# A change to a kernel

A Trainium2 kernel in raw Bass. Each change is traced through the code before it is run; then its result is given, and at the end why.

## The inputs

From the reference program:

~~~python
kernel_name = 'mk_gps_d1_gnn_r8_2c2934'
~~~

The reference program's inputs, by name, type and shape:

~~~text
x: float32 [1250, 1024]
src: int32 [40000]
dst: int32 [40000]
edge_type_8: int32 [40000]
L0_gnn_weight: float32 [8, 1024, 1024]
L0_gnn_root: float32 [1024, 1024]
L0_gnn_bias: float32 [1024]
L0_gnn_w_gate: float32 [2048, 1024]
L0_gnn_b_gate: float32 [1024]
L0_mix_Wq: float32 [1024, 1024]
L0_mix_Wk: float32 [1024, 1024]
L0_mix_Wv: float32 [1024, 1024]
L0_mix_Wg: float32 [1024, 1024]
L0_mix_bg: float32 [1024]
L0_mix_Wo: float32 [1024, 1024]
L0_ffn_W_f: float32 [1024, 2048]
L0_ffn_b_f: float32 [1024]
L0_ffn_W_i: float32 [1024, 2048]
L0_ffn_b_i: float32 [1024]
L0_ffn_W_o: float32 [1024, 2048]
L0_ffn_b_o: float32 [1024]
L0_ffn_W_c: float32 [1024, 2048]
L0_ffn_b_c: float32 [1024]
~~~

## The kernel

This version passes the check below. Parts that the changes do not touch are left out, as marked.

~~~python
from contextlib import ExitStack
import concourse.bass as bass
from concourse import mybir
F32 = mybir.dt.float32
F32R = mybir.dt.float32r
BF16 = mybir.dt.bfloat16
I16 = mybir.dt.int16
I32 = mybir.dt.int32
ALU = mybir.AluOpType
ACT = mybir.ActivationFunctionType
AX = mybir.AxisListType
N = 1250
D = 1024
E = 40000
R = 8
T = 10
K = D // 128
H = 512
HEAD = 64
PAIRS = D // (2 * HEAD)
# ... lines 21 to 32 stand in the diff
COLS = COL0[T]
ROW = 2 * WIDE + 2
HALF_R = R // 2
# ... lines 36 to 45 left out
Y_, R_, V_, K_, X_, G_, Q_, O_, C_, I_, T_, F_ = range(12)
# ... lines 47 to 89 left out
def up(size):
    return (size + 31) // 32 * 32
class Tally:
    def __init__(self, sem):
        self.sem, self.n = sem, 0
    def inc(self, instruction):
        self.n += 1
        instruction.then_inc(self.sem, 1)
    def wait(self, engine):
        engine.wait_ge(self.sem, self.n)
def build(nc, x, src, dst, edge_type, weight, root, bias, w_gate, b_gate, Wq, Wk, Wv, Wg, bg, Wo,
          W_iT, b_i, W_oT, b_o, W_cT, b_c, out):
    with ExitStack() as ctx:
        def sem(name):
            return ctx.enter_context(nc.semaphore(name))
        def dram(name, shape, dt=F32):
            return nc.dram_tensor(name, shape, dt).ap()
# ... lines 107 to 114 left out
        u_d = dram("u_d", [T * 128, D])
        th_d = dram("th_d", [N, D])
        base_d = dram("base_d", [N, D])
# ... lines 118 to 123 stand in the diff
            return slice(t * 128, t * 128 + width(t))
        def half(h):
            return slice(h * H, (h + 1) * H)
        top = [up(nc.sbuf_base)]
        def at(offset, name, shape, dt=F32):
            return nc.alloc_sbuf_tensor_at(name, shape, dt, offset=offset)
        def put(name, shape, dt=F32):
            size = {F32: 4, F32R: 4, I32: 4, BF16: 2}[dt]
            for n in shape[1:]:
                size *= n
            a = at(top[0], name, shape, dt)
            top[0] += up(size)
# ... lines 136 to 142 stand in the diff
        meta = put("meta", [128, 8], I32)
        caps = put("caps", [128, T])
        bad = put("bad", [128, 8])
# ... lines 146 to 148 left out
        ones_all = put("ones_all", [128, 128])
# ... lines 150 to 157 left out
        M = top[0]
        end = nc.sbuf_usable_end
        xr = at(M, "xr", [128, 2, D])
        xnb = at(M + 8192, "xnb", [128, 2, D])
        wx_at = M + 16384
# ... lines 163 to 208 stand in the diff
        kv = at(M + 8192, "kv", [128, PAIRS, 128])
        odd = at(M + 16384, "odd", [128, D])
# ... lines 211 to 217 left out
        x_edge = at(M + 25088, "x_edge", [128, 3], I32)
        x_part = at(M + 25120, "x_part", [128, 2], I32)
# ... lines 220 to 225 stand in the diff
        o1 = at(M + 32288, "o1", [128, 2, 4, GROUPS[0][1]])
        assert M + 32288 + 32 * GROUPS[0][1] <= end
        cring = at(M, "cring", [128, 3, 3, H])
        A = at(M + 18432, "A", [128, T, H])
# ... lines 230 to 235 left out
        acc = ctx.enter_context(nc.psum_tensor("acc", [128, 3, H], F32))
        agg = ctx.enter_context(nc.psum_tensor("agg", [128, 2, H], F32))
        tp = ctx.enter_context(nc.psum_tensor("tp", [128, 2, H], F32))
        misc = ctx.enter_context(nc.psum_tensor("misc", [128, H], F32))
# ... lines 240 to 245 left out
        bias_in, const = sem("bias_in"), sem("const")
        dve_step, pool_step = sem("dve_step"), sem("pool_step")
        x_in = [sem(f"x_in{i}") for i in range(2)]
        xn_st = [sem(f"xn_st{i}") for i in range(2)]
# ... lines 250 to 260 stand in the diff
        edge_in = [sem(f"edge_in{h}") for h in range(2)]
        bad_made, bad_mm, meta_done, zeroed = (sem(n) for n in ("bad_made", "bad_mm", "meta_done", "zeroed"))
# ... lines 263 to 265 left out
        x_in_edge = [sem(f"x_in_edge{i}") for i in range(3)]
# ... lines 267 to 272 stand in the diff
            sem(n) for n in ("neg", "expd", "kv_zero", "kv_done", "kv_sb", "ks_done"))
# ... lines 274 to 356 left out
        def _(sp):
# ... lines 358 to 376 left out
            def store_unit(q):
# ... lines 378 to 387 left out
                if kind == G_:
                    c0, w = GROUPS[i // 4]
                    first = h * H + (i % 4) * 128
                    to, of = g_d[first:first + 128, c0:c0 + w], res[:, q % 3, 0:w]
                elif kind == Y_:
                    first_row = r % HALF_R * N + i * 128
                    to = y_d[r // HALF_R][first_row:first_row + width(i), half(h)]
                    of = res[0:width(i), q % 3, :]
                else:
                    to = {R_: ur_d, V_: v_d, X_: zx_d, O_: base_d, C_: x1_d, F_: out}[kind][rows(i), half(h)]
                    of = res[0:width(i), q % 3, :]
                sp.dma_start(to, of).then_inc(res_st[q % 3], 16)
# ... lines 400 to 405 left out
            def store_codes():
                sp.wait_ge(edges_made, 1)
                sp.wait_ge(tail_made, 1)
# ... lines 409 to 415 stand in the diff
                    sp.dma_start(key_d[h, :].rearrange("(p t) -> p t", p=128), key[:, h, :]).then_inc(key_st, 16)
            def load_keys():
                sp.wait_ge(key_st, 32)
                sp.wait_ge(held_made, 1)
                for h in range(2):
                    sp.dma_start(keyrow[:, h, :], key_d[h, :].rearrange("(o n) -> o n", o=1)
                                 .to_broadcast([128, T * 128])).then_inc(keys_in, 16)
# ... lines 423 to 483 left out
            def general_sums():
                for i in range(2):
                    sp.wait_ge(u_st[i], 16 * (T // 2))
                sp.sem_inc(x_done, 16)
# ... lines 488 to 493 stand in the diff
                        with sp.Fori(0, EC) as c:
                            sp.wait_ge(x_go, t * EC + c + 1)
                            for i, a in enumerate((dst, src, edge_type)):
# ... lines 497 to 499 left out
                        sp.wait_ge(x_go, t * EC + (EC + 1))
                        sp.dma_start(u_d[bass.ds(t * EP, EP), :], U[0][0:EP, :]).then_inc(x_done, 16)
                    sp.wait_ge(x_done, 16 * (T + 1))
                sp.sem_inc(sums_over, 1)
# ... lines 504 to 531 left out
            for q in range(UNITS + 1):
# ... lines 533 to 545 left out
                if q < UNITS:
# ... lines 547 to 552 left out
                    if kind == K_ and i < T - 1:
# ... lines 554 to 566 stand in the diff
                        load_g(0, 0)
# ... lines 568 to 596 left out
                if q:
# ... lines 598 to 606 stand in the diff
            for i in range(2):
                sp.wait_ge(xn_st[i], 16 * (T // 2))
                sp.wait_ge(xs_st[i], 16 * (T // 2))
                sp.wait_ge(th_st[i], 16 * (T // 2))
        @block.tensor
        def _(pe):
# ... lines 613 to 616 left out
            def turn_x(t):
                pe.wait_ge(ln_done, t + 1)
# ... lines 619 to 638 stand in the diff
                q = place(K_, h, t)
# ... lines 640 to 646 left out
                for m in range(4):
# ... lines 648 to 650 left out
                    mm = nc.tensor.matmul(tp[:, 0, 2 * m:2 * m + 2], rows_k[:, m * 128:(m + 1) * 128], ones2[0:w, :],
# ... lines 652 to 681 left out
            def beside(q, k):
                s, i = UNIT[q]
# ... lines 684 to 694 stand in the diff
                if q and k == 5 and KIND[q - 1] == Q_:
# ... lines 696 to 699 left out
                    turn_x1(x1_turn(q))
# ... lines 701 to 706 stand in the diff
                            for h in range(2):
                                mm = nc.tensor.matmul(agg[0:EP, h, :], x_oh[0:EP, 0:EP], part[0:EP, half(h)],
                                                      start=start, stop=not start)
                        mm.then_inc(x_mm, 1)
            pe.wait_ge(const, 3)
# ... lines 712 to 867 left out
        def _(dve):
            step = Tally(dve_step)
            def chain(instruction):
                step.inc(instruction)
                step.wait(dve)
# ... lines 873 to 889 left out
            def ln_x(t):
# ... lines 891 to 894 left out
                step.wait(dve)
                chain(nc.vector.bn_aggr(stats[0:w, 12:14], stats[0:w, 0:12]))
                inverse_sqrt(stats[0:w, 13:14], stats[0:w, 14:15], stats[0:w, 0:1])
                if t >= 2:
                    dve.wait_ge(xn_st[t % 2], 16 * (t // 2))
                    dve.wait_ge(xs_made, t - 1)
# ... lines 901 to 984 stand in the diff
                dve.wait_ge(keys_in, 32)
                chain(nc.vector.tensor_scalar(above[:, :], keyrow[:, h, :], key[:, h, t:t + 1], None, ALU.is_gt))
                chain(nc.vector.tensor_reduce(rank[:, h, t:t + 1], above[:, :], AX.X, ALU.add))
            def ranks_whole(h):
                nc.vector.tensor_copy(slot[:, h, :], rank[:, h, :]).then_inc(ranked, 1)
            def top_of(h, t):
                a = held[:, h, t, :]
                for i in range(WIDE // 8):
                    chain(nc.vector.max(top_codes[:, h, t, 8 * i:8 * i + 8], a))
# ... lines 994 to 1000 stand in the diff
                chain(nc.vector.tensor_scalar(whole[:, :, :], whole[:, :, :], 7, None, ALU.arith_shift_right))
                chain(nc.vector.tensor_copy(source[:, :, :], whole[:, :, :]))
                chain(nc.vector.tensor_scalar(weigh[:, :, :], top, 0.0, float(NOBODY), ALU.is_lt, ALU.mult))
                step.inc(nc.vector.scalar_tensor_tensor(rows_of[:, :, :, 0], source[:, :, :], float(-h * HALF_R * N),
                                                        weigh[:, :, :], ALU.add, ALU.add))
                edge_of = float((h * HALF_R + 1) * N)
                chain(nc.vector.tensor_scalar(relation[:, :, :], source[:, :, :], edge_of, None, ALU.is_ge))
                for r in range(2, HALF_R):
# ... lines 1009 to 1024 stand in the diff
                dve.sem_inc(tabled, 1)
            def columns_over():
# ... lines 1027 to 1035 stand in the diff
            def add_edges(j):
                h, t, c = STEPS[j]
# ... lines 1038 to 1049 left out
                to = odd[:, :] if c % 2 else u[:, :]
# ... lines 1051 to 1055 left out
                if c < 2:
                    nc.vector.tensor_scalar(to, g, scale, None, ALU.mult).then_inc(u_acc, 1)
                elif c < COLS_OF[t]:
                    nc.vector.scalar_tensor_tensor(to, g, scale, to, ALU.mult, ALU.add).then_inc(u_acc, 1)
                else:
                    nc.vector.tensor_tensor(to, g, to, ALU.add).then_inc(u_acc, 1)
                if j in SUMMED:
                    dve.wait_ge(u_acc, added(j))
                    nc.vector.tensor_tensor(u[:, :], u[:, :], odd[:, :], ALU.add).then_inc(u_acc, 1)
            def general_sums():
                dve.wait_ge(meta_done, 1)
                for i in range(2):
# ... lines 1068 to 1073 stand in the diff
                            i = t * EC + c
                            for e in x_in_edge:
                                dve.wait_ge(e, i * 16 + 16)
                            nc.vector.tensor_tensor(x_sum[0:EP, 0:1], x_edge[0:EP, 0:1],
                                                    keybase[0:EP, bass.ds(t, 1)], ALU.subtract).then_inc(x_tab, 1)
                            nc.vector.scalar_tensor_tensor(x_idx[0:EP, 0:1], x_edge[0:EP, 2:3], float(N),
                                                           x_edge[0:EP, 1:2], ALU.mult, ALU.add).then_inc(x_tab, 1)
                            nc.vector.tensor_scalar(x_part[0:EP, 0:1], x_edge[0:EP, 0:1], 127, None, ALU.bitwise_and
                                                    ).then_inc(x_tab, 1)
                            nc.vector.tensor_scalar(x_part[0:EP, 1:2], x_edge[0:EP, 0:1], 7, None,
                                                    ALU.logical_shift_right).then_inc(x_tab, 1)
# ... lines 1085 to 1216 left out
            def make_out(q):
# ... lines 1218 to 1224 left out
                nc.vector.tensor_tensor(a, a, fx[0:w, n % 3, :], ALU.add).then_inc(out_made, 1)
# ... lines 1226 to 1228 left out
            lo_w(0)
            lo_turned(0, x_hi, 1, x_lo)
# ... lines 1231 to 1237 stand in the diff
                for k in range(K):
                    if q and k == 0:
# ... lines 1240 to 1253 left out
                        continue
                    if k == 4 and q < 18 and q % 2 == 1:
# ... lines 1256 to 1284 stand in the diff
                    if q == place(V_, 0, 5) and k == 0:
                        for i in range(2):
                            dve.wait_ge(xn_st[i], 16 * (T // 2))
# ... lines 1288 to 1311 left out
        def _(pool):
            step = Tally(pool_step)
            def chain(instruction):
                step.inc(instruction)
                step.wait(pool)
            def rows_sum(t):
                pool.wait_ge(ln_done, t + 1)
# ... lines 1319 to 1331 stand in the diff
                    runs[:, t, i * RUN:(i + 1) * RUN], None, code_d,
                    bass.IndirectOffsetOnAxis(ap=run_row[:, i, t:t + 1], axis=0),
                    bounds_check=RUN_ROWS - 1, oob_is_err=False).then_inc(runs_in, 16)
            def send_rows(h, t):
                pool.indirect_dma_start(
                    slot_d[h], bass.IndirectOffsetOnAxis(ap=slot[:, h, t:t + 1], axis=0),
                    table[:, h, t, :], None).then_inc(sent[h], 16)
            def gather(j):
# ... lines 1340 to 1342 left out
                if c < COLS_OF[t]:
                    a, index, top = y_d[h], edge[:, h, COL0[t] + c, 0:1], HALF_R * N
                else:
                    a, index, top = (ua_d, ur_d)[c - COLS_OF[t]], whose[:, 1, t, 0:1], N
                pool.indirect_dma_start(
                    ring[:, j % RING, :], None, a, bass.IndirectOffsetOnAxis(ap=index, axis=0),
                    bounds_check=top - 1, oob_is_err=False).then_inc(raw_in[j % RING], 16)
            def send_sums(h, t):
                pool.indirect_dma_start(
                    u_d if h else ua_d, bass.IndirectOffsetOnAxis(ap=whose[:, h, t, 0:1], axis=0),
# ... lines 1353 to 1361 stand in the diff
                        pool.indirect_dma_start(
                            x_inv[0:EP, 0:1], None, inv_d, bass.IndirectOffsetOnAxis(ap=x_idx[0:EP, 1:2], axis=0),
                            bounds_check=128 * B - 1, oob_is_err=False).then_inc(x_scale, 16)
                        for h in range(2):
                            if h:
                                pool.wait_ge(x_rows[0], i * 16 + 16)
                                pool.sem_inc(x_pass_pool, 1)
# ... lines 1369 to 1373 left out
            nc.gpsimd.iota(iota[:, :], pattern=[[1, 128]], base=0, channel_multiplier=0,
                           allow_small_or_imprecise_dtypes=True).then_inc(const, 1)
            nc.gpsimd.memset(ones2[:, :], 1.0).then_inc(const, 1)
            step.wait(pool)
            nc.gpsimd.affine_select(out=ident[:, :], in_=ident[:, :], pattern=[[-1, 128]], base=0,
                                    channel_multiplier=1, compare_op=ALU.not_equal, fill=1.0).then_inc(const, 1)
# ... lines 1380 to 1382 left out
            step.inc(nc.gpsimd.iota(keybase[:, :], pattern=[[EP, T]], base=0, channel_multiplier=0,
                                    allow_small_or_imprecise_dtypes=True))
            step.inc(nc.gpsimd.iota(nodes[:, :], pattern=[[128, T]], base=0, channel_multiplier=1))
            step.inc(nc.gpsimd.iota(turned_key[:, :], pattern=[[-128, T]], base=2047, channel_multiplier=-1,
# ... lines 1387 to 1409 stand in the diff
                pool.wait_ge(ranked, h + 1)
# ... lines 1411 to 1478 left out
~~~

## The check

Each version is built for the chip and then run in the instruction-level simulator with its race detector on. The run must end, and the outputs must be finite and agree with the reference within bounds. A version can fail by a data race, a semaphore race, a deadlock, NaN or inf, wrong values, a read of memory that it has not written, or a refusal by the build. The simulator fills memory that was never written with NaN and refuses most reads of bytes that still belong to an earlier tile. The race detector takes semaphore waits and drains, with what follows from them, as order. Queue order serves between TensorE's matmuls and transposes, except in the row-tile case below; on another engine it does not order a compute instruction's write after an earlier compute instruction's read, whatever the distance. It also counts as data races, when nothing orders them, two engines on one PSUM bank and 32-partition quadrant, reads included; two matmuls from different row tiles of one tiling mode into one bank and quadrant; and two Pool instructions in which different Q7 cores both read or both write the same 16 partitions, the cores being counted from each operand's start partition. A wait on an engine's compute instruction covers its earlier compute instructions. Most reads of SBUF or PSUM bytes last written under another tensor's name are refused, padding included.

## Change 1, to the kernel above

~~~diff
--- before.py
+++ after.py
@@ -21,12 +21,12 @@
 GRAN = 4
 LN_EPS = 1e-5
 EP, EC = 125, 320
-CB = 8
-COUNTS = EC // CB
 B = R * T
+CODES = R * N
 NOBODY = 1 << 20
 RUN = 64
-RUN_ROWS = E // RUN + 2
+RUN_ROWS = E // RUN + 1
+SAMPLES = E // RUN
 COLS_OF = [40, 23, 21, 19, 18, 17, 16, 15, 14, 12]
 WIDE = COLS_OF[0]
 COL0 = [sum(COLS_OF[:t]) for t in range(T + 1)]
@@ -118,6 +118,7 @@
         x1_d = dram("x1_d", [N, D])
         inv_d = dram("inv_d", [128 * B, 1])
         code_d = dram("code_d", [RUN_ROWS, RUN])
+        sample_d = dram("sample_d", [SAMPLES])
         key_d = dram("key_d", [2, T * 128])
         slot_d = [dram(f"slot_d{h}", [T * 128, ROW], I32) for h in range(2)]
         def rows(t):
@@ -136,7 +137,6 @@
             return a
         ident = put("ident", [128, 128])
         iota = put("iota", [128, 128])
-        inv = put("inv", [128, B])
         stats = put("stats", [128, 16])
         x1_stats = put("x1_stats", [128, T, 12])
         x1_scale = put("x1_scale", [128, 2, 8])
@@ -163,46 +163,40 @@
         wx = at(wx_at, "wx", [128, 3, 2, H])
         e_at = wx_at + 12288
         raw_edges = at(e_at, "raw_edges", [128, 4, EC], I32)
-        cells = at(e_at + 5120, "cells", [128, 2, EC], I32)
-        bucket = at(e_at + 7680, "bucket", [128, EC])
-        node = at(e_at + 8960, "node", [128, EC])
-        b80 = at(e_at + 10240, "b80", [128, EC])
-        code = at(e_at + 11520, "code", [128, EC])
-        tmp = at(e_at + 12800, "tmp", [128, EC])
-        falls = at(e_at + 14080, "falls", [128, EC])
-        tail = at(e_at + 15360, "tail", [128, 1])
-        assert e_at + 15392 <= end
-        oh_node = at(wx_at, "oh_node", [128, 2, CB, 128], BF16)
-        oh_bucket = at(wx_at + 4096, "oh_bucket", [128, 2, CB, B], BF16)
-        before = at(wx_at + 6656, "before", [128, 128])
-        assert wx_at + 7168 <= e_at
+        code = at(e_at + 5120, "code", [128, EC])
+        tmp = at(e_at + 6400, "tmp", [128, EC])
+        falls = at(e_at + 7680, "falls", [128, EC])
+        tail = at(e_at + 8960, "tail", [128, 1])
+        samples = at(e_at + 8992, "samples", [128, EC // RUN])
+        assert e_at + 9024 <= end
+        odd_places = at(wx_at + 11264, "odd_places", [128, 2 * RUN])
+        next_places = at(wx_at + 11776, "next_places", [128, 2 * RUN])
         nodes = at(M + 44448, "nodes", [128, T], I32)
-        turned_key = at(M + 44512, "turned_key", [128, T])
-        cnt = at(M + 44576, "cnt", [128, 2, T])
-        deg = at(M + 44672, "deg", [128, T])
+        node_code = at(M + 44512, "node_code", [128, T])
+        turned_key = at(M + 44576, "turned_key", [128, T])
+        cnt = at(M + 44640, "cnt", [128, 2, T])
         key = at(M + 44736, "key", [128, 2, T])
         rank = at(M + 44832, "rank", [128, 2, T])
         slot = at(M + 44928, "slot", [128, 2, T], I32)
-        first = at(M + 45024, "first", [128, T])
+        below_n = at(M + 45024, "below_n", [128, T])
         run_row = at(M + 45088, "run_row", [128, 2, T], I32)
-        run_off = at(M + 45184, "run_off", [128, T])
-        most = at(M + 45248, "most", [128, T])
-        assert M + 45312 <= end and M + 40960 + up(16 * COLS) + 32 * T <= M + 44448
+        most = at(M + 45184, "most", [128, T])
+        assert M + 45248 <= end and M + 40960 + up(16 * COLS) + 32 * T <= M + 44448
         runs = at(M, "runs", [128, T, 2 * RUN])
         held = at(M + 5120, "held", [128, 2, T, 2 * RUN])
-        dist = at(M + 15360, "dist", [128, T, 2 * RUN])
-        inside = at(M + 20480, "inside", [128, T, 2 * RUN])
-        made = at(M + 25600, "made", [128, T, 2 * RUN])
+        within = at(M + 15360, "within", [128, 2, T, 2 * RUN])
+        sample_row = at(M + 5120, "sample_row", [128, SAMPLES])
+        below = at(M + 7680, "below", [128, SAMPLES])
         keyrow = at(M + 15360, "keyrow", [128, 2, T * 128])
         above = at(M + 25600, "above", [128, T * 128])
         top_codes = at(M + 30720, "top_codes", [128, 2, T, WIDE])
         table = at(M + 33920, "table", [128, 2, T, ROW], I32)
-        p_at = M + 15360
-        whole = at(p_at, "whole", [128, T, WIDE], I32)
-        source = at(p_at + 1600, "source", [128, T, WIDE])
-        relation = at(p_at + 3200, "relation", [128, T, WIDE])
-        weigh = at(p_at + 4800, "weigh", [128, T, WIDE])
-        part_w = at(p_at + 6400, "part_w", [128, T, WIDE])
+        relation = at(M, "relation", [128, T, WIDE])
+        weigh = at(M + 1600, "weigh", [128, T, WIDE])
+        source = at(M + 3200, "source", [128, T, WIDE])
+        whole = at(M + 4800, "whole", [128, T, WIDE], I32)
+        of_r = at(M + 3200, "of_r", [128, HALF_R, T, WIDE])
+        inv = at(M + 9600, "inv", [128, HALF_R, T])
         assert M + 33920 + 80 * ROW <= M + 40960
         vld = at(M, "vld", [128, 2, H])
         U = [at(M + 4096, "U0", [128, D]), at(M + 12288, "U1", [128, D])]
@@ -220,6 +214,9 @@
         x_sum = at(M + 25152, "x_sum", [128, 3])
         x_idx = at(M + 25184, "x_idx", [128, 3], I32)
         x_inv = at(M + 25216, "x_inv", [128, 1])
+        x_cnt = at(M + 25248, "x_cnt", [128, B])
+        x_node = at(M + 25568, "x_node", [128, 128], BF16)
+        x_bucket = at(M + 25824, "x_bucket", [128, B], BF16)
         KS = at(M, "KS", [128, PAIRS, 128])
         rden = at(M + 4096, "rden", [128, 2, GROUPS[0][1]])
         o0 = at(M + 12288, "o0", [128, 4, N])
@@ -250,11 +247,9 @@
         xs_st = [sem(f"xs_st{i}") for i in range(2)]
         ln_done, xs_made, x_turned, x_hi, x_lo = (
             sem(n) for n in ("ln_done", "xs_made", "x_turned", "x_hi", "x_lo"))
-        edges_in, cells_made, edges_made, tail_made, codes_st, bg_in = (
-            sem(n) for n in ("edges_in", "cells_made", "edges_made", "tail_made", "codes_st", "bg_in"))
-        sum_const, cnt_oh, cnt_mm, inv_done, inv_st, deg_made, run_mm, run_made, runs_in = (
-            sem(n) for n in ("sum_const", "cnt_oh", "cnt_mm", "inv_done", "inv_st", "deg_made", "run_mm", "run_made",
-                             "runs_in"))
+        edges_in, edges_made, tail_made, codes_st, samples_in, bg_in = (
+            sem(n) for n in ("edges_in", "edges_made", "tail_made", "codes_st", "samples_in", "bg_in"))
+        place_const, run_made, runs_in = sem("place_const"), sem("run_made"), sem("runs_in")
         key_made, key_st, keys_in, ranked, held_made, tabled = (
             sem(n) for n in ("key_made", "key_st", "keys_in", "ranked", "held_made", "tabled"))
         sent = [sem(f"sent{h}") for h in range(2)]
@@ -267,6 +262,9 @@
         x_rows = [sem(f"x_rows{h}") for h in range(2)]
         x_uin, x_tab, x_scale, x_ghi, x_glo, x_mm, x_go, x_done = (
             sem(n) for n in ("x_uin", "x_tab", "x_scale", "x_ghi", "x_glo", "x_mm", "x_go", "x_done"))
+        xc_in = [sem(f"xc_in{i}") for i in range(2)]
+        xc_tab, xc_oh, xc_mm, xc_go, xc_inv, xc_st = (
+            sem(n) for n in ("xc_tab", "xc_oh", "xc_mm", "xc_go", "xc_inv", "xc_st"))
         x_pass_dve, x_pass_pool, x_pass_sp = sem("x_pass_dve"), sem("x_pass_pool"), sem("x_pass_sp")
         v_in = [sem(f"v_in{i}") for i in range(2)]
         neg, expd, kv_zero, kv_done, kv_sb, ks_done = (
@@ -409,7 +407,15 @@
                 sp.dma_start(code_d[0:E // RUN, :].rearrange("a b -> (a b)").rearrange("(p c) -> p c", p=EP),
                              code[0:EP, :]).then_inc(codes_st, 16)
                 sp.dma_start(code_d[E // RUN:RUN_ROWS, :].rearrange("a b -> (a b)").rearrange("(p c) -> p c", c=1),
-                             tail[:, :]).then_inc(codes_st, 16)
+                             tail[0:RUN, :]).then_inc(codes_st, 16)
+                sp.dma_start(sample_d.rearrange("(p c) -> p c", p=EP), samples[0:EP, :]).then_inc(codes_st, 16)
+            def load_samples():
+                sp.wait_ge(codes_st, 48)
+                for i in range(2):
+                    sp.wait_ge(xn_st[i], 16 * (T // 2))
+                    sp.wait_ge(xs_st[i], 16 * (T // 2))
+                sp.dma_start(sample_row[:, :], sample_d.rearrange("(o n) -> o n", o=1).to_broadcast([128, SAMPLES])
+                             ).then_inc(samples_in, 16)
             def store_keys():
                 sp.wait_ge(key_made, 1)
                 for h in range(2):
@@ -488,6 +494,14 @@
                 sp.wait_ge(meta_done, 1)
                 general = sp.value_load(meta[0:1, 0:1], min_val=0, max_val=1)
                 with sp.If(general > 0):
+                    with sp.Fori(0, EC) as c:
+                        sp.wait_ge(xc_go, c + 1)
+                        for i, a in enumerate((dst, edge_type)):
+                            sp.dma_start(x_edge[0:EP, 2 * i:2 * i + 1],
+                                         a[bass.ds(c * EP, EP)].rearrange("(p o) -> p o", o=1)).then_inc(xc_in[i], 16)
+                    sp.wait_ge(xc_inv, 1)
+                    sp.dma_start(inv_d.rearrange("(n b) o -> n (b o)", b=B), x_cnt[:, :]).then_inc(xc_st, 16)
+                    sp.wait_ge(xc_st, 16)
                     with sp.Fori(0, T) as t:
                         sp.wait_ge(x_done, t * 16 + 16)
                         sp.dma_start(U[0][0:EP, :], ur_d[bass.ds(t * EP, EP), :]).then_inc(x_uin, 16)
@@ -554,13 +568,15 @@
                         load_v(h, i + 1)
                     if q == 20:
                         store_codes()
-                    if q == 43:
+                    if q == 21:
+                        load_samples()
+                    if q == 41:
                         store_keys()
-                    if q == 47:
+                    if q == 42:
                         load_keys()
-                    if q == 63:
+                    if q == 61:
                         load_edges(0)
-                    if q == 69:
+                    if q == 76:
                         load_edges(1)
                     if q == place(Q_, 0, 0):
                         general_sums()
@@ -598,9 +614,6 @@
                     store_unit(q - 1)
                     if KIND[q - 1] == C_ and STAGE[UNIT[q - 1][0]][2] == 0:
                         store_x1(UNIT[q - 1][1])
-                if q == 63:
-                    sp.wait_ge(inv_done, 2)
-                    sp.dma_start(inv_d.rearrange("(n b) o -> n (b o)", b=B), inv[:, :]).then_inc(inv_st, 16)
             for i in range(3):
                 sp.wait_ge(res_st[i], 16 * max(stores_to(q) for q in range(i, UNITS, 3)))
             sp.wait_ge(x1_st, 16 * T)
@@ -619,20 +632,8 @@
                 if t:
                     pe.wait_ge(x_lo, t)
                 turn_rows(lambda k: xnb[0:width(t), t % 2, k * 128:(k + 1) * 128], width(t)).then_inc(x_turned, 1)
-            def count_step(n):
-                pe.wait_ge(cnt_oh, 2 * (n + 1))
-                for j in range(CB):
-                    mm = nc.tensor.matmul(misc[:, 0:B], oh_node[0:EP, n % 2, j, :], oh_bucket[0:EP, n % 2, j, :],
-                                          start=(n == 0 and j == 0), stop=(n == COUNTS - 1 and j == CB - 1))
-                mm.then_inc(cnt_mm, 1)
-            def run_starts():
-                pe.wait_ge(deg_made, 1)
-                pe.wait_ge(inv_done, 1)
-                pe.wait_ge(sum_const, 2)
+            def any_bad():
                 pe.wait_ge(const, 4)
-                nc.tensor.matmul(misc[:, 128:128 + T], before[:, :], deg[:, :], start=True, stop=True)
-                nc.tensor.matmul(misc[:, 256:256 + T], ones_all[:, :], deg[:, :], start=True, stop=True).then_inc(run_mm, 1)
-            def any_bad():
                 pe.wait_ge(bad_made, 1)
                 nc.tensor.matmul(misc[:, 0:2], ones_all[:, :], bad[:, 6:8], start=True, stop=True).then_inc(bad_mm, 1)
             def kv_tile(h, t):
@@ -684,11 +685,7 @@
                 kind, _, h = STAGE[s]
                 if q < 18 and q % 2 == 1 and k == 2:
                     turn_x((q + 1) // 2)
-                if k in (1, 5) and 0 <= 2 * q + k // 5 - 41 < COUNTS:
-                    count_step(2 * q + k // 5 - 41)
-                if q == 42 and k == 2:
-                    run_starts()
-                if q == 76 and k == 2:
+                if q == 79 and k == 2:
                     any_bad()
                 if q and k == 6 and KIND[q - 1] == K_:
                     kv_tile(STAGE[UNIT[q - 1][0]][2], UNIT[q - 1][1])
@@ -701,6 +698,10 @@
             def general_sums():
                 general = pe.value_load(meta[0:1, 0:1], min_val=0, max_val=1)
                 with pe.If(general > 0):
+                    with pe.Fori(0, EC) as c:
+                        pe.wait_ge(xc_oh, c * 2 + 2)
+                        nc.tensor.matmul(agg[:, 0, 0:B], x_node[0:EP, :], x_bucket[0:EP, :], start=True, stop=True
+                                         ).then_inc(xc_mm, 1)
                     with pe.Fori(0, T * EC) as i:
                         pe.wait_ge(x_glo, i + 1)
                         for part, start in ((x_big, True), (x_raw, False)):
@@ -901,84 +902,50 @@
                     dve.wait_ge(x_turned, t - 1)
                 nc.vector.tensor_scalar(xnb[0:w, t % 2, :], xr[0:w, t % 2, :], stats[0:w, 12:13], stats[0:w, 14:15],
                                         ALU.subtract, ALU.mult).then_inc(ln_done, 1)
-            def edge_cells():
+            def edge_order():
                 dve.wait_ge(edges_in, 96)
-                dst_i = raw_edges[0:EP, 1, :]
-                step.inc(nc.vector.tensor_scalar(cells[0:EP, 0, :], dst_i, 7, None, ALU.logical_shift_right))
-                chain(nc.vector.tensor_scalar(cells[0:EP, 1, :], dst_i, 127, None, ALU.bitwise_and))
-                nc.vector.tensor_copy(bucket[0:EP, :], cells[0:EP, 0, :]).then_inc(cells_made, 1)
-                nc.vector.tensor_copy(node[0:EP, :], cells[0:EP, 1, :]).then_inc(cells_made, 1)
                 step.inc(nc.vector.memset(bad[:, :], 0.0))
-                chain(nc.vector.tensor_tensor(falls[0:EP, :], raw_edges[0:EP, 3, :], dst_i, ALU.is_gt))
+                chain(nc.vector.tensor_tensor(falls[0:EP, :], raw_edges[0:EP, 3, :], raw_edges[0:EP, 1, :], ALU.is_gt))
                 step.inc(nc.vector.tensor_reduce(bad[0:EP, 0:1], falls[0:EP, :], AX.X, ALU.max))
-            def count_step(n):
-                if n == 0:
-                    dve.wait_ge(edges_made, 1)
-                    dve.wait_ge(cells_made, 2)
-                if n >= 2:
-                    dve.wait_ge(cnt_mm, n - 1)
-                for out_oh, value, wide in ((oh_node, node, 128), (oh_bucket, b80, B)):
-                    nc.vector.tensor_tensor(
-                        out_oh[0:EP, n % 2, :, :],
-                        value[0:EP, n * CB:(n + 1) * CB].unsqueeze(2).to_broadcast([EP, CB, wide]),
-                        iota[0:EP, 0:wide].unsqueeze(1).to_broadcast([EP, CB, wide]), ALU.is_equal).then_inc(cnt_oh, 1)
-            def in_degrees():
-                dve.wait_ge(cnt_mm, COUNTS)
-                counts = misc[:, 0:B].rearrange("p (r t) -> p t r", t=T)
-                for h in range(2):
-                    step.inc(nc.vector.tensor_reduce(cnt[:, h, :], counts[:, :, h * HALF_R:(h + 1) * HALF_R], AX.X,
-                                                     ALU.add))
-                step.wait(dve)
-                nc.vector.tensor_tensor(deg[:, :], cnt[:, 0, :], cnt[:, 1, :], ALU.add).then_inc(deg_made, 1)
-                nc.vector.tensor_scalar(inv[:, :], misc[:, 0:B], 1.0, None, ALU.max).then_inc(inv_done, 1)
-                dve.wait_ge(const, 4)
-                chain(nc.vector.tensor_scalar(key[:, :, :], cnt[:, :, :], 4095.0, 2048.0, ALU.min, ALU.mult))
+            def count_below(t):
+                if t == 0:
+                    dve.wait_ge(samples_in, 16)
+                    dve.wait_ge(const, 4)
+                chain(nc.vector.tensor_scalar(below[:, :], sample_row[:, :], node_code[:, t:t + 1], None, ALU.is_lt))
+                chain(nc.vector.tensor_reduce(below_n[:, t:t + 1], below[:, :], AX.X, ALU.add))
+            def run_places():
+                chain(nc.vector.tensor_scalar(most[:, :], below_n[:, :], 1.0, 1.0, ALU.max, ALU.subtract))
+                nc.vector.tensor_copy(run_row[:, 0, :], most[:, :]).then_inc(run_made, 1)
+                nc.vector.tensor_copy(run_row[:, 1, :], below_n[:, :]).then_inc(run_made, 1)
+                dve.wait_ge(run_made, 2)
+                chain(nc.vector.tensor_scalar(run_row[:, 1, :], most[:, :], 1.0, None, ALU.add))
+                dve.sem_inc(run_made, 1)
+            def across(a):
+                return a.unsqueeze(2).to_broadcast([128, T, 2 * RUN])
+            def everywhere(a):
+                return a.unsqueeze(1).to_broadcast([128, T, 2 * RUN])
+            def run_codes():
+                dve.wait_ge(runs_in, 16 * 2 * T)
+                chain(nc.vector.tensor_tensor(runs[:, :, :], runs[:, :, :], across(node_code[:, :]), ALU.subtract))
+            def run_half(h):
+                lowest, beyond = float(h * HALF_R * N), float((h + 1) * HALF_R * N)
+                chain(nc.vector.tensor_scalar(within[:, h, :, :], runs[:, :, :], lowest, None, ALU.is_ge))
+                chain(nc.vector.scalar_tensor_tensor(within[:, h, :, :], runs[:, :, :], beyond, within[:, h, :, :],
+                                                     ALU.is_lt, ALU.mult))
+                step.inc(nc.vector.tensor_reduce(bad[:, 1 + h:2 + h], within[:, h, :, 2 * RUN - 1], AX.X, ALU.max))
+                chain(nc.vector.tensor_reduce(cnt[:, h, :], within[:, h, :, :], AX.X, ALU.add))
+            def run_keys():
+                chain(nc.vector.tensor_scalar(key[:, :, :], cnt[:, :, :], 2048.0, None, ALU.mult))
                 nc.vector.tensor_tensor(key[:, :, :], key[:, :, :],
                                         turned_key[:, :].unsqueeze(1).to_broadcast([128, 2, T]), ALU.add
                                         ).then_inc(key_made, 1)
-                dve.wait_ge(inv_done, 1)
-                nc.vector.reciprocal(inv[:, :], inv[:, :]).then_inc(inv_done, 1)
-                dve.wait_ge(deg_made, 1)
-                chain(nc.vector.tensor_reduce(most[:, 0:1], deg[:, :], AX.X, ALU.max))
-                step.inc(nc.vector.tensor_scalar(bad[:, 1:2], most[:, 0:1], float(RUN), None, ALU.subtract))
-            def run_places():
-                dve.wait_ge(run_mm, 1)
-                within, total = misc[:, 128:128 + T], misc[:, 256:256 + T]
-                chain(nc.vector.tensor_tensor_scan(first[:, :], total, deg[:, :], 0.0, ALU.add, ALU.bypass))
-                chain(nc.vector.tensor_tensor(first[:, :], first[:, :], total, ALU.subtract))
-                chain(nc.vector.tensor_tensor(first[:, :], first[:, :], within, ALU.add))
-                chain(nc.vector.tensor_copy(slot[:, 0, :], first[:, :]))
-                nc.vector.tensor_scalar(run_row[:, 0, :], slot[:, 0, :], 6, None, ALU.logical_shift_right
-                                        ).then_inc(run_made, 1)
-                step.inc(nc.vector.tensor_scalar(slot[:, 1, :], slot[:, 0, :], RUN - 1, None, ALU.bitwise_and))
-                dve.wait_ge(run_made, 1)
-                nc.vector.tensor_scalar(run_row[:, 1, :], run_row[:, 0, :], 1.0, None, ALU.add).then_inc(run_made, 1)
-                step.wait(dve)
-                chain(nc.vector.tensor_copy(run_off[:, :], slot[:, 1, :]))
-            def across(a):
-                return a.unsqueeze(2).to_broadcast([128, T, 2 * RUN])
-            def places():
-                return iota[:, :].unsqueeze(1).to_broadcast([128, T, 2 * RUN])
-            def run_inside():
-                for i in range(2):
-                    dve.wait_ge(xn_st[i], 16 * (T // 2))
-                    dve.wait_ge(xs_st[i], 16 * (T // 2))
-                chain(nc.vector.tensor_tensor(dist[:, :, :], places(), across(run_off[:, :]), ALU.subtract))
-                chain(nc.vector.tensor_tensor(inside[:, :, :], dist[:, :, :], across(deg[:, :]), ALU.is_lt))
-                chain(nc.vector.scalar_tensor_tensor(inside[:, :, :], dist[:, :, :], 0.0, inside[:, :, :], ALU.is_ge,
-                                                     ALU.mult))
-            def run_keys():
-                dve.wait_ge(runs_in, 16 * 2 * T)
-                chain(nc.vector.scalar_tensor_tensor(made[:, :, :], runs[:, :, :], float(2 * RUN), places(), ALU.mult,
-                                                     ALU.add))
-                chain(nc.vector.tensor_tensor(made[:, :, :], made[:, :, :], places(), ALU.add))
-                chain(nc.vector.tensor_scalar(made[:, :, :], made[:, :, :], 1.0, None, ALU.add))
-            def run_half(h):
-                chain(nc.vector.scalar_tensor_tensor(held[:, h, :, :], runs[:, :, :], float(HALF_R * N),
-                                                     inside[:, :, :], ALU.is_ge if h else ALU.is_lt, ALU.mult))
-                chain(nc.vector.tensor_tensor(held[:, h, :, :], held[:, h, :, :], made[:, :, :], ALU.mult))
-                chain(nc.vector.tensor_tensor(held[:, h, :, :], held[:, h, :, :], places(), ALU.subtract))
-                chain(nc.vector.tensor_scalar(held[:, h, :, :], held[:, h, :, :], -1.0, None, ALU.add))
+                dve.wait_ge(place_const, 2)
+                chain(nc.vector.scalar_tensor_tensor(runs[:, :, :], runs[:, :, :], float(2 * RUN),
+                                                     everywhere(odd_places[:, :]), ALU.mult, ALU.add))
+            def hold_half(h):
+                chain(nc.vector.tensor_tensor(held[:, h, :, :], within[:, h, :, :], runs[:, :, :], ALU.mult))
+                chain(nc.vector.tensor_tensor(held[:, h, :, :], held[:, h, :, :], everywhere(next_places[:, :]),
+                                              ALU.subtract))
                 if h == 1:
                     dve.sem_inc(held_made, 1)
             def rank_tile(h, t):
@@ -994,7 +961,7 @@
                     if i + 1 < WIDE // 8:
                         chain(nc.vector.match_replace(a, top_codes[:, h, t, 8 * i:8 * i + 8], a, -1e6))
             def tables(h):
-                dve.wait_ge(codes_st, 32)
+                dve.wait_ge(codes_st, 48)
                 top = top_codes[:, h, :, :]
                 rows_of = table[:, h, :, 0:2 * WIDE].rearrange("p t (c e) -> p t c e", e=2)
                 chain(nc.vector.tensor_copy(whole[:, :, :], top))
@@ -1009,16 +976,28 @@
                     chain(nc.vector.scalar_tensor_tensor(relation[:, :, :], source[:, :, :],
                                                          float((h * HALF_R + r) * N), relation[:, :, :], ALU.is_ge,
                                                          ALU.add))
+                chain(nc.vector.tensor_scalar(weigh[:, :, :], top, 0.0, None, ALU.is_ge))
+            def tables_weights(h):
+                top = top_codes[:, h, :, :]
+                rows_of = table[:, h, :, 0:2 * WIDE].rearrange("p t (c e) -> p t c e", e=2)
                 for r in range(HALF_R):
-                    to = part_w if r else weigh
-                    n = (h * HALF_R + r) * T
-                    chain(nc.vector.scalar_tensor_tensor(
-                        to[:, :, :], relation[:, :, :], float(r),
-                        inv[:, n:n + T].unsqueeze(2).to_broadcast([128, T, WIDE]), ALU.is_equal, ALU.mult))
-                    if r:
-                        chain(nc.vector.tensor_tensor(weigh[:, :, :], weigh[:, :, :], part_w[:, :, :], ALU.add))
-                step.inc(nc.vector.scalar_tensor_tensor(rows_of[:, :, :, 1].bitcast(F32), top, 0.0, weigh[:, :, :],
-                                                        ALU.is_ge, ALU.mult))
+                    step.inc(nc.vector.scalar_tensor_tensor(of_r[:, r, :, :], relation[:, :, :], float(r),
+                                                            weigh[:, :, :], ALU.is_equal, ALU.mult))
+                step.wait(dve)
+                for r in range(HALF_R):
+                    step.inc(nc.vector.tensor_reduce(inv[:, r, :], of_r[:, r, :, :], AX.X, ALU.add))
+                step.wait(dve)
+                chain(nc.vector.tensor_scalar(inv[:, :, :], inv[:, :, :], 1.0, None, ALU.max))
+                chain(nc.vector.reciprocal(inv[:, :, :], inv[:, :, :]))
+                for r in range(HALF_R):
+                    step.inc(nc.vector.tensor_tensor(of_r[:, r, :, :], of_r[:, r, :, :],
+                                                     inv[:, r, :].unsqueeze(2).to_broadcast([128, T, WIDE]), ALU.mult))
+                step.wait(dve)
+                for r in (0, 2):
+                    step.inc(nc.vector.tensor_tensor(of_r[:, r, :, :], of_r[:, r, :, :], of_r[:, r + 1, :, :], ALU.add))
+                step.wait(dve)
+                step.inc(nc.vector.tensor_tensor(rows_of[:, :, :, 1].bitcast(F32), of_r[:, 0, :, :], of_r[:, 2, :, :],
+                                                 ALU.add))
                 step.inc(nc.vector.tensor_copy(table[:, h, :, 2 * WIDE], nodes[:, :]))
                 step.inc(nc.vector.tensor_copy(table[:, h, :, 2 * WIDE + 1].bitcast(F32), cnt[:, h, :]))
                 step.wait(dve)
@@ -1027,9 +1006,9 @@
                 for h in range(2):
                     dve.wait_ge(edge_in[h], 16 * (T + 1))
                     chain(nc.vector.tensor_tensor(most[:, :], whose[:, h, :, 1].bitcast(F32), caps[:, :], ALU.subtract))
-                    chain(nc.vector.tensor_reduce(bad[:, 2 + h:3 + h], most[:, :], AX.X, ALU.max))
-                chain(nc.vector.tensor_reduce(bad[:, 4:5], bad[:, 0:4], AX.X, ALU.max))
-                nc.vector.tensor_scalar(bad[:, 6:7], bad[:, 4:5], 0.0, None, ALU.is_gt).then_inc(bad_made, 1)
+                    chain(nc.vector.tensor_reduce(bad[:, 3 + h:4 + h], most[:, :], AX.X, ALU.max))
+                chain(nc.vector.tensor_reduce(bad[:, 5:6], bad[:, 0:5], AX.X, ALU.max))
+                nc.vector.tensor_scalar(bad[:, 6:7], bad[:, 5:6], 0.0, None, ALU.is_gt).then_inc(bad_made, 1)
             def which_path():
                 dve.wait_ge(bad_mm, 1)
                 nc.vector.tensor_scalar(meta[:, 0:1], misc[:, 0:1], 0.5, None, ALU.is_gt).then_inc(meta_done, 1)
@@ -1068,6 +1047,31 @@
                     dve.wait_ge(u_st[i], 16 * (T // 2))
                 general = dve.value_load(meta[0:1, 0:1], min_val=0, max_val=1)
                 with dve.If(general > 0):
+                    nc.vector.memset(x_cnt[:, :], 0.0).then_inc(xc_go, 1)
+                    with dve.Fori(0, EC) as c:
+                        for e in xc_in:
+                            dve.wait_ge(e, c * 16 + 16)
+                        nc.vector.tensor_scalar(x_part[0:EP, 0:1], x_edge[0:EP, 0:1], 127, None, ALU.bitwise_and
+                                                ).then_inc(xc_tab, 1)
+                        nc.vector.tensor_scalar(x_part[0:EP, 1:2], x_edge[0:EP, 0:1], 7, None,
+                                                ALU.logical_shift_right).then_inc(xc_tab, 1)
+                        dve.wait_ge(xc_tab, c * 4 + 2)
+                        nc.vector.tensor_copy(x_sum[0:EP, 0:1], x_part[0:EP, 0:1]).then_inc(xc_tab, 1)
+                        nc.vector.scalar_tensor_tensor(x_sum[0:EP, 1:2], x_edge[0:EP, 2:3], float(T),
+                                                       x_part[0:EP, 1:2], ALU.mult, ALU.add).then_inc(xc_tab, 1)
+                        dve.wait_ge(xc_tab, c * 4 + 4)
+                        nc.vector.tensor_tensor(x_node[0:EP, :], iota[0:EP, :], x_sum[0:EP, 0:1].to_broadcast([EP, 128]),
+                                                ALU.is_equal).then_inc(xc_oh, 1)
+                        nc.vector.tensor_tensor(x_bucket[0:EP, :], iota[0:EP, 0:B], x_sum[0:EP, 1:2].to_broadcast([EP, B]),
+                                                ALU.is_equal).then_inc(xc_oh, 1)
+                        dve.wait_ge(xc_mm, c + 1)
+                        dve.wait_ge(xc_go, c + 1)
+                        nc.vector.tensor_tensor(x_cnt[:, :], agg[:, 0, 0:B], x_cnt[:, :], ALU.add).then_inc(xc_go, 1)
+                    dve.wait_ge(xc_go, EC + 1)
+                    nc.vector.tensor_scalar(x_cnt[:, :], x_cnt[:, :], 1.0, None, ALU.max).then_inc(xc_tab, 1)
+                    dve.wait_ge(xc_tab, 4 * EC + 1)
+                    nc.vector.reciprocal(x_cnt[:, :], x_cnt[:, :]).then_inc(xc_inv, 1)
+                    dve.wait_ge(xc_st, 16)
                     dve.sem_inc(x_go, 1)
                     with dve.Fori(0, T) as t:
                         with dve.Fori(0, EC) as c:
@@ -1231,7 +1235,6 @@
             for n in range(1, 4):
                 lo_w(n)
             ln_x(1)
-            edge_cells()
             for n in range(4, 8):
                 lo_w(n)
             for q in range(UNITS + 1):
@@ -1256,29 +1259,33 @@
                         lo_turned((q + 1) // 2, x_hi, (q + 1) // 2 + 1, x_lo)
                     if k == 0 and q < 16 and q % 2 == 0:
                         ln_x(q // 2 + 2)
-                    if k in (1, 5) and 0 <= 2 * q + k // 5 - 40 < COUNTS:
-                        count_step(2 * q + k // 5 - 40)
-                    if q == 41 and k == 3:
-                        in_degrees()
-                    if q == 42 and k == 5:
+                    if q == 17 and k == 6:
+                        edge_order()
+                    if 23 <= q < 28 and k in (2, 6):
+                        count_below(2 * (q - 23) + k // 6)
+                    if q == 28 and k == 2:
                         run_places()
-                    if q == 43 and k == 2:
-                        run_inside()
-                    if q == 45 and k == 2:
+                    if q == 36 and k == 2:
+                        run_codes()
+                    if q in (36, 37) and k == 6:
+                        run_half(q - 36)
+                    if q == 38 and k == 2:
                         run_keys()
-                    if q in (45, 46) and k == 6:
-                        run_half(q - 45)
-                    if 48 <= q < 48 + T and k in (1, 5):
-                        rank_tile((q - 48) // 5, 2 * ((q - 48) % 5) + k // 5)
-                    if q in (53, 58) and k == 0:
-                        ranks_whole((q - 53) // 5)
-                    if 48 <= q < 48 + T and k in (2, 6):
-                        top_of((q - 48) // 5, 2 * ((q - 48) % 5) + k // 5)
-                    if q in (59, 61) and k == 2:
-                        tables((q - 59) // 2)
-                    if q == 75 and k == 5:
+                    if q in (38, 39) and k == 6:
+                        hold_half(q - 38)
+                    if k == 1 and 41 <= q < 71 and (q - 41) % 3 < 2:
+                        top_of((q - 41) // 15, 2 * ((q - 41) % 15 // 3) + (q - 41) % 3)
+                    if k == 5 and 43 <= q < 73 and (q - 43) % 3 < 2:
+                        rank_tile((q - 43) // 15, 2 * ((q - 43) % 15 // 3) + (q - 43) % 3)
+                    if q in (58, 73) and k == 1:
+                        ranks_whole((q - 58) // 15)
+                    if q in (58, 73) and k == 2:
+                        tables((q - 58) // 15)
+                    if q in (59, 74) and k == 1:
+                        tables_weights((q - 59) // 15)
+                    if q == 78 and k == 5:
                         columns_over()
-                    if q == 77 and k == 2:
+                    if q == 80 and k == 2:
                         which_path()
                     for j in STEP_AT.get(K * q + k, ()):
                         add_edges(j)
@@ -1319,13 +1326,15 @@
                 a = xr[0:width(t), t % 2, :]
                 nc.gpsimd.tensor_tensor(a, a, xnb[0:width(t), t % 2, :], ALU.add).then_inc(xs_made, 1)
             def edge_codes():
-                pool.wait_ge(cells_made, 2)
-                step.inc(nc.gpsimd.tensor_copy(code[0:EP, :], raw_edges[0:EP, 0, :]))
+                pool.wait_ge(edges_in, 96)
+                step.inc(nc.gpsimd.tensor_copy(code[0:EP, :], raw_edges[0:EP, 1, :]))
                 chain(nc.gpsimd.tensor_copy(tmp[0:EP, :], raw_edges[0:EP, 2, :]))
-                chain(nc.gpsimd.tensor_scalar(b80[0:EP, :], tmp[0:EP, :], float(T), None, ALU.mult))
-                chain(nc.gpsimd.tensor_tensor(b80[0:EP, :], b80[0:EP, :], bucket[0:EP, :], ALU.add))
+                step.inc(nc.gpsimd.tensor_scalar(code[0:EP, :], code[0:EP, :], float(CODES), None, ALU.mult))
                 chain(nc.gpsimd.tensor_scalar(tmp[0:EP, :], tmp[0:EP, :], float(N), None, ALU.mult))
                 chain(nc.gpsimd.tensor_tensor(code[0:EP, :], code[0:EP, :], tmp[0:EP, :], ALU.add))
+                chain(nc.gpsimd.tensor_copy(tmp[0:EP, :], raw_edges[0:EP, 0, :]))
+                chain(nc.gpsimd.tensor_tensor(code[0:EP, :], code[0:EP, :], tmp[0:EP, :], ALU.add))
+                chain(nc.gpsimd.tensor_copy(samples[0:EP, :], code[0:EP, 0:EC:RUN]))
                 pool.sem_inc(edges_made, 1)
             def read_run(i, t):
                 pool.indirect_dma_start(
@@ -1353,9 +1362,9 @@
                     U[t % 2][:, :], None, bounds_check=N - 1, oob_is_err=False).then_inc((u_st if h else ua_st)[t % 2], 16)
             def general_sums():
                 pool.wait_ge(meta_done, 1)
-                pool.wait_ge(inv_st, 16)
                 general = pool.value_load(meta[0:1, 0:1], min_val=0, max_val=1)
                 with pool.If(general > 0):
+                    pool.wait_ge(xc_st, 16)
                     with pool.Fori(0, T * EC) as i:
                         pool.wait_ge(x_tab, i * 9 + 9)
                         pool.sem_inc(x_pass_pool, 1)
@@ -1387,23 +1396,25 @@
                                     allow_small_or_imprecise_dtypes=True))
             step.inc(nc.gpsimd.memset(ones_all[:, :], 1.0))
             step.wait(pool)
+            chain(nc.gpsimd.tensor_copy(node_code[:, :], nodes[:, :]))
+            chain(nc.gpsimd.tensor_scalar(node_code[:, :], node_code[:, :], float(CODES), None, ALU.mult))
             pool.sem_inc(const, 1)
-            nc.gpsimd.memset(tail[:, :], 0.0).then_inc(tail_made, 1)
+            nc.gpsimd.memset(tail[:, :], float(1 << 24)).then_inc(tail_made, 1)
             edge_codes()
             pool.wait_ge(w_lo, 5)
-            nc.gpsimd.memset(before[:, :], 1.0).then_inc(sum_const, 1)
+            nc.gpsimd.iota(odd_places[:, :], pattern=[[2, 2 * RUN]], base=1, channel_multiplier=0,
+                           allow_small_or_imprecise_dtypes=True).then_inc(place_const, 1)
+            nc.gpsimd.iota(next_places[:, :], pattern=[[1, 2 * RUN]], base=1, channel_multiplier=0,
+                           allow_small_or_imprecise_dtypes=True).then_inc(place_const, 1)
             rows_sum(1)
-            pool.wait_ge(sum_const, 1)
-            nc.gpsimd.affine_select(out=before[:, :], in_=before[:, :], pattern=[[1, 128]], base=0,
-                                    channel_multiplier=-1, compare_op=ALU.is_gt, fill=0.0).then_inc(sum_const, 1)
             for t in range(2, T):
                 rows_sum(t)
-            pool.wait_ge(codes_st, 32)
+            pool.wait_ge(codes_st, 48)
             for i in range(2):
                 pool.wait_ge(xn_st[i], 16 * (T // 2))
                 pool.wait_ge(xs_st[i], 16 * (T // 2))
+            pool.wait_ge(run_made, 3)
             for i in range(2):
-                pool.wait_ge(run_made, i + 1)
                 for t in range(T):
                     read_run(i, t)
             for h in range(2):
~~~

### Trace

1. The diff, hunk by hunk.
- Constants: CB and COUNTS go. CODES = 10000, RUN_ROWS = 626, SAMPLES = 625.
- DRAM: `sample_d` is added.
- SBUF: the one-hot tiles, `before` and the old `inv` go. `samples`, `odd_places`, `next_places`, `node_code`, `below_n`, `within`, `sample_row`, `below`, `of_r` and a new `inv` come. The table scratch moves to M..M+9760.
- General path: `x_cnt`, `x_node`, `x_bucket` and the xc_* semaphores.
- SP: shorter tail store, sample store and `load_samples` at q=21. Key, edge and inv transfers are moved or removed.
- PE: count matmuls are removed, `any_bad` moves to q=79, and a general count loop is added.
- DVE: `edge_cells`, `count_step` and `in_degrees` are replaced by `edge_order`, `count_below` and `run_*`. Table weights are rebuilt.
- Pool: codes are made from dst, type and src. `node_code` and two iotas are added, and `before` goes.

2. Is the code exact in fp32? The maximum is 1249·10000 + 9999 = 12,499,999, below 2^24. The tail is 2^24 and `node_code` peaks at 12,790,000, so differences are exact. `within` zeroes everything outside 0..9999. Inside, 9999·128 + 255 is about 1.28 million. Then code·128 + (2i+1) − (i+1) = code·128 + i, and outside −(i+1). `arith_shift_right` by 7 gives the code or −1. This closes.

3. Are the run rows in bounds? EC/RUN = 5 samples on 125 partitions make 625. `below_n` is 0..625, row 0 is 0..624 and row 1 is 1..625, against `RUN_ROWS - 1` = 625. The tail store is 64 elements from `tail[0:RUN, :]` for one row of 64. A run reaching slot 127 sets `bad[:, 1 + h]`; caps use columns 3 and 4, and the reduction over 0:5 covers all of them. This holds.

4. Semaphore counts. `codes_st` gets 3·16 = 48 and each user waits for 48. `run_made` gets two copies, then `dve.sem_inc(run_made, 1)` after a chained rewrite: 3, as `pool.wait_ge(run_made, 3)` wants. `runs_in` is 20·16. Keys are made at q=38 and stored at q=41; `held_made` comes at q=39, before the q=42 load. `load_edges(1)` at q=76 follows tables at q=73 and 74. No cycle appears in these lines.

5. `sample_row` (M+5120..7620) and `below` (7680..10180) lie on `xr` and `xnb`. `load_samples` waits for `xn_st` and `xs_st`, and DVE waits for `samples_in`, so the order carries over. `held` comes after chained reads.

6. Does the table scratch overwrite live data? `of_r` ends at M+9600 and `inv` at 9760. At q=58 `top_of` is on h=1, whose `held` starts at 10240. `held[:, 0]` ended with `top_of` at q=55. Inside `tables_weights`, `of_r` covers `source` and `whole` only after their chained readers. No overlap remains.

7. `top_codes` (30720..33920) reaches into `raw_edges` and the first 128 bytes of `code`. Their last reader outside DVE is the code store; `samples_in` was issued after `codes_st` 48. DVE's own read in `edge_order` at q=17 is chained.

8. General loop: `xc_go` starts at 1. SP loads for c, DVE adds 4 to `xc_tab` and 2 to `xc_oh`, PE answers with `xc_mm`, DVE brings `xc_go` to c+2. SP's next load waits for that value, so `x_edge` is not overwritten early. `x_cnt` is inverted after `xc_tab` 4·EC+1. The counts agree.

9. `odd_places` and `next_places`: at wx_at+11264 and wx_at+11776, 512 bytes each, ending at 12288. `wx` is `[128, 3, 2, H]`, so it is six pieces of 2048 bytes. The last piece, slot 2 plane 1, is bytes 10240..12288, and both new tiles lie in it. Pool writes them after `pool.wait_ge(w_lo, 5)`. Which split of `wx` does that wait cover?

10. DVE runs `lo_w(0)`, `lo_w` 1..3, `ln_x(1)`, then `lo_w` 4..7. The body of `lo_w` and the loads are left out; its name, the semaphore's name and the counts suggest one `w_lo` step per n, so 5 covers n = 0..4. The removed `before` lay at 6656..7168, in slot 1 plane 1. With pieces filled as slot n%3, plane (n//3)%2, that piece belongs to n=4, exactly matching a wait of 5. With slot (n//2)%3, plane n%2, it belongs to n=3, which 5 also covers.

11. Under either filling the sixth piece belongs to n=5, so it would need `w_lo` at 6. The wait stayed at 5 although the tiles moved from piece 3 to piece 5. A filling of slot n%3 with both planes per n would also give slot 2 to n=5.

12. Does another line order the iotas after `lo_w(5)`? Before them Pool has `edge_codes`, which now waits only for `edges_in` 96; the removed `cells_made` wait came before `lo_w(4)` on DVE anyway. `rows_sum(1)` stands after the iotas. `place_const` orders the later DVE reads after Pool's writes, not Pool's writes after DVE's `lo_w(5)` read. The Trainium skill describes the engines as independent processors that synchronise only through semaphores. So Pool's write and the `lo_w(5)` read (with the load feeding it) look unordered.

13. Remaining places. `any_bad` waits for `const` 4 and `bad_made` itself. `inv_st` leaves with its store, replaced by `xc_st`. `above` (25600..30720) covers the two place tiles only from q=43, after `hold_half` is chained. Pool's iotas into fp32 pass `allow_small_or_imprecise_dtypes=True`, and they and the strided copy on 125 partitions are SBUF only.

14. Weighing: arithmetic, counts and other overlays close. The one access without a covering line is the iota pair in the last `wx` piece behind a wait still sized for the old place. The omitted body of `lo_w` leaves doubt, but the plausible fillings agree on n=5. The forecast is a data race in `wx` between Pool's iotas and the sixth weight split or its load.

Verdict before the run: it fails with a data race (chance of passing: 32 in 100).

### Result

The version passed the check. It also gave the right result on a Trainium2 chip.

## Why change 1 passed

A near version read memory that it had not written, or went out of bounds:

~~~text
RuntimeError: Attempt to read data for sbuf tensor keyrow_95 (id: 52) accessed memory that's potentially conflicting with
  - weigh_102 (line 130, 
~~~

From that version to this one:

~~~diff
--- before.py
+++ after.py
@@ -192,12 +192,10 @@
         top_codes = at(M + 30720, "top_codes", [128, 2, T, WIDE])
         table = at(M + 33920, "table", [128, 2, T, ROW], I32)
-        p_at = M + 15360
-        whole = at(p_at, "whole", [128, T, WIDE], I32)
-        source = at(p_at + 1600, "source", [128, T, WIDE])
-        relation = at(p_at + 3200, "relation", [128, T, WIDE])
-        weigh = at(p_at + 4800, "weigh", [128, T, WIDE])
-        of_r = at(p_at + 6400, "of_r", [128, HALF_R, T, WIDE])
-        inv = at(p_at + 12800, "inv", [128, HALF_R, T])
-        assert p_at + 12960 <= M + 30720
+        relation = at(M, "relation", [128, T, WIDE])
+        weigh = at(M + 1600, "weigh", [128, T, WIDE])
+        source = at(M + 3200, "source", [128, T, WIDE])
+        whole = at(M + 4800, "whole", [128, T, WIDE], I32)
+        of_r = at(M + 3200, "of_r", [128, HALF_R, T, WIDE])
+        inv = at(M + 9600, "inv", [128, HALF_R, T])
         assert M + 33920 + 80 * ROW <= M + 40960
         vld = at(M, "vld", [128, 2, H])
@@ -1071,5 +1069,6 @@
                         nc.vector.tensor_tensor(x_cnt[:, :], agg[:, 0, 0:B], x_cnt[:, :], ALU.add).then_inc(xc_go, 1)
                     dve.wait_ge(xc_go, EC + 1)
-                    chain(nc.vector.tensor_scalar(x_cnt[:, :], x_cnt[:, :], 1.0, None, ALU.max))
+                    nc.vector.tensor_scalar(x_cnt[:, :], x_cnt[:, :], 1.0, None, ALU.max).then_inc(xc_tab, 1)
+                    dve.wait_ge(xc_tab, 4 * EC + 1)
                     nc.vector.reciprocal(x_cnt[:, :], x_cnt[:, :]).then_inc(xc_inv, 1)
                     dve.wait_ge(xc_st, 16)
~~~

The place most easily broken is the `tables` scratch, because `tables(0)` runs at q=58, k=2, between the two halves of the ranking. `rank_tile(1, 0)` follows at q=58, k=5, and the h=1 ranks run to q=71, each reading `keyrow[:, h, :]`.

`keyrow` occupies M+15360..M+25600, and its h=1 row begins at M+20480. In the near version `p_at = M + 15360` put `weigh` at M+20160..M+21760, so it covered the first 1280 bytes of that live row; `of_r` (M+21760..M+28160) covered the rest. The message, cut off as printed, names `keyrow` as the tensor read and `weigh` as a conflicting one. The deciding rule is the check's stated one: most reads of SBUF or PSUM bytes last written under another tensor's name are refused.

Here `weigh = at(M + 1600, ...)`, and the scratch ends with `inv` at M+9760, below `keyrow`. Beneath it, `runs` (M..M+5120) was last read by the chained `hold_half(1)` at q=39. `held[:, 0]` (M+5120..M+10240) was last used by the chained `top_of(0, 9)` at q=54, and `held[:, 1]` starts at M+10240. `tables(1)` at q=73 comes after the last rank.

The trace in hindsight. The forecast was wrong. Step 9's addresses are right, but steps 10 to 12 built a race from the omitted body of `lo_w`: "its name, the semaphore's name and the counts suggest one `w_lo` step per n". The filling of `wx` and the meaning of 5 were assumed, and step 14 counted agreement among invented fillings as evidence. The passing run reported no race on the place tiles; which n fills their piece of `wx` is not shown. Step 11's last filling, slot n%3 with both planes per n, was refutable on the page: n=7 would refill slot 1, where the earlier kernel's `before` was written after the same `w_lo` 5.

Step 6 tested the scratch only against `held` and against its own tiles. It never named `keyrow`, although `rank_tile` at q=58 to 71 still reads it; comparing M+9760 with M+15360 closes that. It also gave the last h=0 `top_of` as q=55. The guard `(q - 41) % 3 < 2` makes it q=54, harmless to its conclusion.

To carry over. When scratch tiles are overlaid and a per-half phase is interleaved with another half's work, list every buffer the other half still reads after the scratch is written, and compare byte ranges. A suspicion whose deciding lines are in omitted code should not carry the verdict.
